# Second edge pass: a third of the one-hot edge tiles built on the Scalar engine instead of the Vector engine

A Trainium2 kernel in raw Bass, reviewed for correctness before it was run.

## The reference

~~~python
import numpy as np
import jax
import jax.numpy as jnp
def _softmax(x, axis=-1):
    return jax.nn.softmax(x, axis=axis)
def _gelu(x):
    return jax.nn.gelu(x, approximate=True)
def _silu(x):
    return jax.nn.silu(x)
def _sigmoid(x):
    return jax.nn.sigmoid(x)
def _layernorm(x, axis=-1, eps=1e-05):
    m = jnp.mean(x, axis=axis, keepdims=True)
    v = jnp.var(x, axis=axis, keepdims=True)
    return (x - m) / jnp.sqrt(v + eps)
def _scatter_add(tgt, idx, src, axis=0):
    return tgt.at[idx].add(src)
def _segment_sum(src, seg, n):
    return jax.ops.segment_sum(src, seg, n)
kernel_name = 'mk_gnn_ffn_d1_gnn_r8_130099'
def setup_inputs(seed: int=0):
    np.random.seed(seed)
    _w = jnp.asarray
    def _rec_inputs():
        import jax
        import jax.numpy as jnp
        _gk = jax.random.key(seed)
        x = -0.0006008 + 1.001 * jax.random.normal(jax.random.fold_in(_gk, 1), (6250, 256), jnp.float32)
        _s = jax.random.randint(jax.random.fold_in(_gk, 2), (50000,), 0, 6250, jnp.int32)
        _d = jax.random.randint(jax.random.fold_in(_gk, 3), (50000,), 0, 6250, jnp.int32)
        _loop = jnp.arange(6250, dtype=jnp.int32)
        src = jnp.concatenate([_s, _d, _loop])
        dst = jnp.concatenate([_d, _s, _loop])
        _o = jnp.argsort(dst, stable=True)
        src = src[_o]
        dst = dst[_o]
        return (x, src, dst)
    x, src, dst = _rec_inputs()
    def _L0_gnn_setup():
        import jax, jax.numpy as jnp
        import numpy as np
        N_NODES = 1250
        N_EDGES = 20000
        D = 256
        P = 2.0
        key = jax.random.key(seed)
        k1, k2, k3, k4 = jax.random.split(key, 4)
        X = jax.random.normal(k1, (N_NODES, D), dtype=jnp.float32)
        edge_index = jax.random.randint(k2, (2, N_EDGES), 0, N_NODES, dtype=jnp.int64)
        scale = 1.0 / np.sqrt(D)
        W_root = jax.random.normal(k3, (D, D), dtype=jnp.float32) * scale
        W_neigh = jax.random.normal(k4, (D, D), dtype=jnp.float32) * scale
        b = jnp.zeros((D,), dtype=jnp.float32)
        return {'X': X, 'edge_index': edge_index, 'W_root': W_root, 'W_neigh': W_neigh, 'b': b}
    _L0_gnn_all = _L0_gnn_setup()
    _L0_gnn_in = {k: v for k, v in _L0_gnn_all.items() if k in ('W_root', 'W_neigh', 'b')}
    del _L0_gnn_all
    def _L0_ffn_setup():
        import jax, jax.numpy as jnp
        import numpy as np
        E, D, H, TOP_K = (6, 256, 256, 2)
        ROUTER_H = D // 2
        key = jax.random.key(seed)
        ks = jax.random.split(key, 12)
        s = 1.0 / np.sqrt(D)
        sh = 1.0 / np.sqrt(H)
        sr = 1.0 / np.sqrt(ROUTER_H)
        return {'features': jax.random.normal(ks[0], (8, 512, D), dtype=jnp.float32), 'router_w1': jax.random.uniform(ks[1], (D, ROUTER_H), jnp.float32, -s, s), 'router_b1': jnp.zeros((ROUTER_H,), jnp.float32), 'router_w2': jax.random.uniform(ks[2], (ROUTER_H, E), jnp.float32, -sr, sr), 'router_b2': jnp.zeros((E,), jnp.float32), 'expert_w1': jax.random.uniform(ks[3], (E, D, H), jnp.float32, -s, s), 'expert_b1': jnp.zeros((E, H), jnp.float32), 'expert_w2': jax.random.uniform(ks[4], (E, H, H), jnp.float32, -sh, sh), 'expert_b2': jnp.zeros((E, H), jnp.float32), 'expert_w3': jax.random.uniform(ks[5], (E, H, D), jnp.float32, -sh, sh), 'expert_b3': jnp.zeros((E, D), jnp.float32)}
    _L0_ffn_all = _L0_ffn_setup()
    _L0_ffn_in = {k: v for k, v in _L0_ffn_all.items() if k in ('router_w1', 'router_b1', 'router_w2', 'router_b2', 'expert_w1', 'expert_b1', 'expert_w2', 'expert_b2', 'expert_w3', 'expert_b3')}
    del _L0_ffn_all
    return {'x': x, 'src': src, 'dst': dst, 'L0_gnn_W_root': _L0_gnn_in['W_root'], 'L0_gnn_W_neigh': _L0_gnn_in['W_neigh'], 'L0_gnn_b': _L0_gnn_in['b'], 'L0_ffn_router_w1': _L0_ffn_in['router_w1'], 'L0_ffn_router_b1': _L0_ffn_in['router_b1'], 'L0_ffn_router_w2': _L0_ffn_in['router_w2'], 'L0_ffn_router_b2': _L0_ffn_in['router_b2'], 'L0_ffn_expert_w1': _L0_ffn_in['expert_w1'], 'L0_ffn_expert_b1': _L0_ffn_in['expert_b1'], 'L0_ffn_expert_w2': _L0_ffn_in['expert_w2'], 'L0_ffn_expert_b2': _L0_ffn_in['expert_b2'], 'L0_ffn_expert_w3': _L0_ffn_in['expert_w3'], 'L0_ffn_expert_b3': _L0_ffn_in['expert_b3']}
def reference(x, src, dst, L0_gnn_W_root, L0_gnn_W_neigh, L0_gnn_b, L0_ffn_router_w1, L0_ffn_router_b1, L0_ffn_router_w2, L0_ffn_router_b2, L0_ffn_expert_w1, L0_ffn_expert_b1, L0_ffn_expert_w2, L0_ffn_expert_b2, L0_ffn_expert_w3, L0_ffn_expert_b3):
    import jax
    import jax.numpy as jnp
    def _L0_gnn_ref(X, edge_index, W_root, W_neigh, b):
        import jax, jax.numpy as jnp
        import numpy as np
        N_NODES = 1250
        N_EDGES = 20000
        D = 256
        P = 2.0
        n = X.shape[0]
        row, col = (edge_index[0], edge_index[1])
        ones = jnp.ones((row.shape[0],), dtype=X.dtype)
        deg = jax.ops.segment_sum(ones, row, num_segments=n)
        denom = jnp.maximum(deg, 1.0)[:, None]
        neigh_sum = jax.ops.segment_sum(X[col], row, num_segments=n)
        neigh_mean = neigh_sum / denom
        H = jax.nn.relu(X @ W_root + neigh_mean @ W_neigh + b)
        diffs = jnp.abs(H[row] - H[col]) ** P
        gg = jax.ops.segment_sum(diffs, row, num_segments=n) / denom
        return jnp.tanh(gg)
    def _L0_ffn_ref(features, router_w1, router_b1, router_w2, router_b2, expert_w1, expert_b1, expert_w2, expert_b2, expert_w3, expert_b3):
        import jax, jax.numpy as jnp
        import numpy as np
        E, D, H, TOP_K = (6, 256, 256, 2)
        ROUTER_H = D // 2
        rh = jax.nn.relu(features @ router_w1 + router_b1)
        expert_logits = jax.nn.softmax(rh @ router_w2 + router_b2, axis=-1)
        top_w, top_i = jax.lax.top_k(expert_logits, TOP_K)
        routing_weights = jax.nn.softmax(top_w, axis=-1)
        h1 = jax.nn.relu(jnp.einsum('bsd,edh->bseh', features, expert_w1) + expert_b1)
        h2 = jax.nn.relu(jnp.einsum('bseh,ehf->bsef', h1, expert_w2) + expert_b2)
        expert_out = jnp.einsum('bsef,efo->bseo', h2, expert_w3) + expert_b3
        sel = jnp.take_along_axis(expert_out, top_i[:, :, :, None], axis=2)
        combined = jnp.sum(sel * routing_weights[..., None], axis=2)
        return combined
    edge_index = jnp.stack([src, dst])
    x = x + _L0_gnn_ref(_layernorm(x, axis=-1), edge_index, L0_gnn_W_root, L0_gnn_W_neigh, L0_gnn_b)
    x = x + _L0_ffn_ref(_layernorm(x, axis=-1)[None], L0_ffn_router_w1, L0_ffn_router_b1, L0_ffn_router_w2, L0_ffn_router_b2, L0_ffn_expert_w1, L0_ffn_expert_b1, L0_ffn_expert_w2, L0_ffn_expert_b2, L0_ffn_expert_w3, L0_ffn_expert_b3)[0]
    return x
_drawn_inputs = setup_inputs
def setup_inputs(seed=0):
    import zlib
    import numpy as np
    out = dict(_drawn_inputs(seed))
    spreads = {'L0_gnn_b': (0.0, 0.1),
     'L0_ffn_router_b1': (0.0, 0.1),
     'L0_ffn_router_b2': (0.0, 0.1),
     'L0_ffn_expert_b1': (0.0, 0.767),
     'L0_ffn_expert_b2': (0.0, 0.325),
     'L0_ffn_expert_b3': (0.0, 0.1)}
    factors = {}
    for name, (base, spread) in spreads.items():
        noise = np.random.default_rng([zlib.crc32(name.encode()), seed]).standard_normal(out[name].shape)
        drawn = base * np.exp(spread * noise) if base else spread * noise
        out[name] = jnp.asarray(drawn.astype(out[name].dtype))
    for name, factor in factors.items():
        out[name] = (out[name] * factor).astype(out[name].dtype)
    return out
~~~

## The kernel before

This version passed the check below.

Parts that the change does not touch are left out, as marked.

~~~python
from contextlib import ExitStack
import concourse.bass as bass
from concourse import mybir
F32 = mybir.dt.float32
F16 = mybir.dt.float16
I32 = mybir.dt.int32
I16 = mybir.dt.int16
U32 = mybir.dt.uint32
ALU = mybir.AluOpType
ACT = mybir.ActivationFunctionType
AX_X = mybir.AxisListType.X
P = 128
EPS = 1e-5
SQUARES = 10
HOTS = 6
BANKS = 4
LAG = 3
OFFS = 8
TOP_PAD = 8
GROUP = 4
ALL_ONE = dict(allow_small_or_imprecise_dtypes=True)
class Count:
# ... lines 23 to 27 left out
def gnn_moe_kernel(nc, x, x_cols, x_cols_last, src, dst, w_root, w_neigh, b_gnn, rw1, rb1, rw2, rb2,
                   ew1, eb1, ew2, eb2, ew3, eb3, out):
    N, D = x.shape
    E = src.shape[0]
    NE, _, HID = ew1.shape
    RH = rw1.shape[1]
    KD = D // P
    KH = HID // P
    NB = -(-N // P)
    LAST = N - (NB - 1) * P
    FULL, TAIL = divmod(E, P)
    T = FULL + (TAIL > 0)
    C = 8
    TC = -(-T // C)
    TW = C * TC
    CC, TH, NB2 = 2 * C, TC // 2, 2 * NB
    R8 = 16
    ROW_BITS, LANE_BITS = 4, 7
    assert 1 << ROW_BITS == R8 and 1 << LANE_BITS == P
    RT = P // R8
    GG = -(-((TH * P + 2 * NB * (R8 - 1)) // R8) // P)
    HI = GG * R8
    UNIT, UNITS = 2, 4
    assert UNIT * UNITS == RT and UNIT == 2
    NT = ((E + NB * (R8 - 1)) // R8 + NB * (UNIT - 1) + RT - UNIT) // RT
    MIX = NB
    PER = (NT - MIX) // MIX
    STEP_ROWS, STEP_COLS = MIX + 1, PER + UNITS
    order = [t for q in range(MIX) for t in (*range(NT - 1 - PER * q, NT - 1 - PER * (q + 1), -1), q)]
    order += range(NT - 1 - PER * MIX, MIX - 1, -1)
    assert len(order) == NT and NT - MIX - PER * MIX <= STEP_COLS
    first = [0]
    for t in order:
        first.append(first[-1] + (UNITS if t < MIX else 1))
    steps = [(g, t, u) for g, t in enumerate(order) for u in (range(UNITS) if t < MIX else (None,))]
    NSTEP = len(steps)
    NTR = -(-NT // R8) * R8
    SPARE_ROW = NTR * RT
    TJ = -(-NT // P)
    W1 = D + 2
    W2 = 2 * D
    CODE = 256
    HALF = 1024
    BIAS = 32768
    KEY_STEP = 64
    LAST_KEY = float(-(-(E + 1) * KEY_STEP // 1000) * 1000)
    assert NB <= KEY_STEP and LAST_KEY + E * KEY_STEP < 1 << 24
    SLOTS = 24
    RING = (16, 12)
    BT = 13
    BY_BN, XSET = 25, 4
    Z_AT, ZR = 6, 8
    MR = 14
    BY_POOL = (0, 3)
    FIRST = 12
    DIGIT = 64
    ROWS_T = TC + 4
    BY_ACT = 8
    PR = 8
    HR, XS = 1, 3
    YB, YG, XR = 4, 6, 4
    SPREAD = 64
    IN_PASS, PIECE = 10, 8
    DENSE, LATE = 1, 2
    AHEAD = 6
    HALVED = 20
    with ExitStack() as ctx:
        def sb(name, shape, dt=F32):
            return ctx.enter_context(nc.sbuf_tensor(name, shape, dt))
        def sem(name):
            return ctx.enter_context(nc.semaphore(name))
        def flat(a):
            return a.rearrange("p c b -> p (c b)")
        xn_table = nc.dram_tensor("xn_table", [NB * P, D], F32, kind="Internal").ap()
        h_table = nc.dram_tensor("h_table", [NB * P, D], F32, kind="Internal").ap()
        SPARE_STEP = -(-C * GG * P // NB)
        edge_list = [nc.dram_tensor(f"edge_list_{i}", [SPARE_ROW + NB * SPARE_STEP + C * GG * P, R8], F32,
                                    kind="Internal").ap() for i in range(2)]
        block_of = nc.dram_tensor("block_of", [1, STEP_ROWS * STEP_COLS], I32, kind="Internal").ap()
        node = sb("node", [P, NB, D])
        big = sb("big", [P, NB * W2])
        assert NB * C * P <= 2 * NB * W2 and ROWS_T <= P
        hot_t = big[:, 0:NB * C * P // 2].bitcast(F16).rearrange("p (b n) -> p b n", b=NB)
        acc = big[:, :]
        arena = sb("arena", [P, SLOTS * W1 + 2 * D])
        assert TC == 2 * TH and TH % BT == 0 and NB2 <= P
        src_i, dst_i = (arena[:, i * TW:(i + 1) * TW].bitcast(I32) for i in range(2))
        pairs = arena[:, 2 * TW:6 * TW].bitcast(F16).rearrange("p (a t q) -> p a t q", a=4, q=2)
# ... lines 116 to 148 left out
        rows2 = arena[:, 0:SLOTS * D].rearrange("p (r w) -> p r w", w=D)
        graph = sb("graph", [P, HOTS * P + NT + NTR + STEP_ROWS * STEP_COLS + 344])
        hot = graph[:, 0:HOTS * P].rearrange("p (r m) -> p r m", m=P)
        idx = graph[:, HOTS * P:HOTS * P + NT].bitcast(U32)
        local = graph[:, HOTS * P + NT:HOTS * P + NT + NTR]
        assert SLOTS * D <= SLOTS * W1 + 2 * D and RING[0] <= SLOTS
        offs = graph[0:1, HOTS * P + NT + NTR:HOTS * P + NT + NTR + STEP_ROWS * STEP_COLS].bitcast(I32)
        iota = sb("iota", [P, P])
        ident = sb("ident", [P, P])
        below = sb("below", [P, P])
        ones = sb("ones", [P, P])
        iota_h = hot[:, 0, 0:P // 2].bitcast(F16)
        rownum = sb("rownum", [P, GG])
# ... lines 162 to 190 left out
        banks = ctx.enter_context(nc.psum_tensor("ps", [P, 8 * 512], F32))
# ... lines 192 to 218 left out
        XAT = -(-taken // D)
# ... lines 220 to 242 left out
        NG = len(groups)
        cut = [0, 8, NG]
        chunks = [range(groups[i][0], groups[j - 1][-1] + 1) for i, j in zip(cut, cut[1:])]
        NS = len(chunks)
        sorted_in = [len(c) for c in chunks[:-1]] + [len(chunks[-1]) - DENSE]
        dense_tiles = [(b, i) for b in range(NB - DENSE, NB) for i in range(NE)]
        ND = len(dense_tiles)
        tiles_in = [(2 * P * n + NE * (P - 1)) // P for n in sorted_in]
        tile0 = [sum(tiles_in[:s]) for s in range(NS + 1)]
        XT = tile0[-1]
        CB, CT = max(len(c) for c in chunks), max(tiles_in)
        assert CT <= P
        W12 = KD * HID + KH * HID + 2 * KH
        REC = W12 + KH * D + D
# ... lines 257 to 279 left out
        NBR = 2 * NE * KH + 1
# ... lines 281 to 287 left out
        shift = carve(NB)
        lane_no = carve(1)
        tok, y_row = (carve(XT, dt=U32) for _ in range(2))
        rec_at = carve(XT, dt=I32)
        chosen = carve(2, NB)
        spot = carve(2, CB)
        lane_of_two, tile_of_two = (carve(2 * CB).bitcast(F16).rearrange("p (c b q) -> p c b q", c=2, q=2) for _ in range(2))
        spot_i, part_i = (carve(2 * CB, dt=I32) for _ in range(2))
        ex = carve(8, NE)
        ex_i = small[:, 2 * GROUP * TOP_PAD:2 * GROUP * TOP_PAD + NE].bitcast(I32)
        dense_gate, dense_part = (carve(DENSE, NE) for _ in range(2))
        carve = carver(graph[:, 0:HOTS * P])
        CTE = CT + CT % 2
        pick = carve(CB, TOP_PAD)
        scal = carve(6, CB)
        tile_hot = graph[:, HOTS * P + NT - PIECE * CTE:HOTS * P + NT].bitcast(F16)
        lane_hot = local[:, NT - PIECE * P // 2:NT].bitcast(F16).rearrange("p (b m) -> p b m", b=PIECE)
        assert all(n % PIECE == 0 for n in sorted_in)
        pieces = [2 * n // PIECE for n in sorted_in]
        piece0 = [sum(pieces[:s]) for s in range(NS)]
        carve = carver(late[:, HR * GROUP * D + GROUP * P:])
        member, total, cumul, place = (carve(NE * CB) for _ in range(4))
        past = carve(CT, NE - 1)
        picked = carve(2, NE * CB)
        carve = carver(arena)
        WR = 3
        wbuf = carve(WR, W12)
        xT = carve(2, KD * P)
        xnT_last = carve(GROUP, KD, P)
        beside_rows = arena[:, (RING[1] + SQUARES) * D:(RING[1] + SQUARES) * D + GROUP * D]
        xnT_pass = beside_rows.rearrange("p (b k m) -> p b k m", b=GROUP, k=KD)
        xg = beside_rows.rearrange("p (r d) -> p r d", r=XR)
        assert XR == GROUP
        tops = mean_of[:, 0:2 * NB].rearrange("p (b c) -> p b c", c=2)
        top4, top4_i = (small[:, i * GROUP * TOP_PAD:(i + 1) * GROUP * TOP_PAD].rearrange("p (b m) -> p b m", m=TOP_PAD)
                        for i in range(2))
        h_again = late[:, 0:HR * GROUP * D].rearrange("p (r b d) -> p r b d", r=HR, b=GROUP)
        row_b3 = late[0:1, GROUP * D + D:GROUP * D + D + NE * D]
        rh = late[:, HR * GROUP * D:HR * GROUP * D + GROUP * P]
        x1 = by_block[:, :, 0:D]
        xn = by_block[:, :, D:W2]
        y_in = by_block[:, 0:YG, D:W2]
        y_out = by_block[:, YG:YG + YB, D:W2]
        h1, h2 = (by_block[:, YG + YB + i:YG + YB + i + 2, D:W2] for i in (0, 2))
        assert YG + YB + 4 <= len(chunks[0]) and KH * P == D
        assert HR * GROUP * D + GROUP * P <= late.shape[1]
        BLOCKS2 = 64
        assert NB <= BLOCKS2 and 2 * BLOCKS2 == P and XT <= P
        y_table = nc.dram_tensor("y_by_token", [4 * BLOCKS2 * P, D], F32, kind="Internal").ap()
# ... lines 337 to 380 left out
        s_kept = sem("sums_of_units_kept")
        s_jump = sem("row_jumps_and_ends_made")
        s_passed = sem("passed_rows_marked")
        s_jumped = sem("row_jumps_summed")
        s_dest = sem("list_rows_made")
        s_scat = [sem(f"rows_scattered_{i}") for i in range(2)]
        s_cleared = sem("sums_cleared_by_dma")
        s_xt = [sem(f"x_columns_in_{i}") for i in range(2)]
        s_xpad = sem("x_pad_set")
        s_seg = sem("blocks_by_rank_and_segments_made")
        s_offs = sem("offsets_moved")
        s_var = sem("variances_and_their_roots_made")
        s_zP = sem("z_product")
        s_z = sem("z_made")
        s_zout = [sem(f"z_rows_written_{i}") for i in range(2)]
        s_lists = [sem(f"list_loaded_{i}") for i in ("even", "odd_first", "odd_rest")]
        s_listT = sem("list_turned")
        s_idx = sem("index_step")
        s_one = sem("ones_set")
        s_row = [sem(f"row_in_{i}") for i in range(max(RING))]
        s_hot = [sem(f"edge_hot_made_{i}") for i in (1, 2)]
        s_sum = [sem(f"tile_summed_{i}") for i in (1, 2)]
        s_add = [sem(f"tile_added_{i}") for i in (1, 2)]
        s_sq = sem("rows_squared")
        s_rP = sem("bias_spread_and_root_products")
        s_rA = sem("bias_and_roots_kept")
        s_pre = sem("h_summed")
        s_h = sem("h_made")
        s_half = sem("degree_terms_kept")
        s_hout = [sem(f"h_rows_written_{i}") for i in range(2)]
        s_hin = [sem(f"h_again_{i}") for i in range(HR)]
        s_xin = [sem(f"x_again_{i}") for i in range(XS)]
        s_u = sem("half_product")
        s_vv = sem("variation_summed")
        s_tanh = sem("variation_tanh")
        s_x1 = sem("x1_made")
        s_stat = sem("x1_stats_made")
        s_rw = sem("router_weights_in")
        s_ew = sem("expert_weights_in")
        s_bT = sem("biases_turned")
        s_pad = sem("route_constants_set")
        s_even = sem("half_width_tables_made")
        s_b3 = sem("last_bias_spread_by_pe")
        s_b3a = sem("last_bias_kept")
        s_ag = sem("route_stat_step")
        s_shift = sem("route_shift_made")
        s_xn2 = sem("route_xn_made")
        s_xnT = sem("route_xn_turned")
        s_xnM = sem("route_xn_moved")
# ... lines 430 to 456 left out
        N_EDGE_DMA = 2 + 2 * (TAIL > 0)
# ... lines 458 to 471 left out
        def sp_edges(e):
# ... lines 473 to 481 left out
            for a in edge_list:
                e.dma_start(a[0:SPARE_ROW, :].rearrange("(p k) a -> p (k a)", p=P), local[:, :]).then_inc(s_zeroed, 16)
            for i in range(bn_sets + 4):
                sp_x_rows(e, i)
# ... lines 486 to 500 left out
            e.dma_start(acc[:, sorting_end:NB * W2 - over].rearrange("p (n w) -> p n w", w=NTR),
                        local.unsqueeze(1).to_broadcast([P, times, NTR])).then_inc(s_cleared, 16)
            e.dma_start(acc[:, NB * W2 - over:NB * W2], local[:, 0:over]).then_inc(s_cleared, 16)
        def sp_x_rows(e, i):
            blocks, at_ = x_sets[i], i % 3 * XSET
# ... lines 506 to 516 left out
        def pool_edges(e):
            e.iota(iota[:, :], [[1, P]], base=0, channel_multiplier=0, **ALL_ONE).then_inc(s_const, 1)
            e.iota(seg_k[:, 0:PER], [[-RT, PER]], base=(NT - 1) * RT, channel_multiplier=-PER * RT,
                   **ALL_ONE).then_inc(s_const, 1)
            e.iota(rownum[:, :], [[P, GG]], base=0, channel_multiplier=1, **ALL_ONE).then_inc(s_const, 1)
            e.memset(ones[:, :], 1.0).then_inc(s_const, 1)
            e.memset(local[:, :], 0.0).then_inc(s_const, 1)
            e.memset(ident[:, :], 0.0).then_inc(s_const, 1)
            e.iota(tie, [[0, 1]], base=0, channel_multiplier=1, **ALL_ONE).then_inc(s_const, 1)
            e.wait_ge(s_const, 7)
            e.affine_select(out=ident[:, :], in_=ident[:, :], compare_op=ALU.not_equal, fill=1.0, base=0,
# ... lines 528 to 538 left out
            e.affine_select(out=to_row[0:TC, NB2 - 1:NB2], in_=to_row[0:TC, NB2 - 1:NB2], compare_op=ALU.is_ge,
                            fill=0.0, base=-TH, pattern=[[0, 1]], channel_multiplier=1).then_inc(s_strip, 1)
            e.iota(minus, [[-1, NB]], base=0, channel_multiplier=0, **ALL_ONE).then_inc(s_minus_b, 1)
            e.memset(earlier[0:ROWS_T, :], 1.0).then_inc(s_earlier, 1)
            e.wait_ge(s_earlier, 1)
# ... lines 544 to 560 left out
            e.affine_select(out=carry, in_=carry, compare_op=ALU.not_equal, fill=1.0, base=-NB, pattern=[[1, NB2]],
                            channel_multiplier=-1).then_inc(s_earlier, 1)
            e.iota(seg_k[:, PER:STEP_COLS], [[UNIT, UNITS]], base=0, channel_multiplier=RT, **ALL_ONE).then_inc(s_earlier, 1)
            e.memset(same, 0.0).then_inc(s_region, 1)
            e.memset(of_half, 1.0).then_inc(s_region, 1)
# ... lines 566 to 580 left out
            for b in range(NB):
                if by_pool(b):
                    e.wait_ge(s_pick, b - MR + 1)
                    e.tensor_scalar(mask[b % MR], bucket_h, float(b), None, ALU.is_equal).then_inc(s_mask, 1)
            e.wait_ge(s_asq, NB - BY_BN)
            e.memset(node[:, NB - 1, :], 0.0).then_inc(s_xpad, 1)
            e.wait_ge(s_pick, NB)
            e.iota(count_h, [[1, GG * P]], base=0, channel_multiplier=0, **ALL_ONE).then_inc(s_region, 1)
            e.iota(far, [[CODE, MIX]], base=0, channel_multiplier=CODE * ((N - MIX) // P), **ALL_ONE).then_inc(s_region, 1)
            for c in range(CC):
                e.wait_ge(s_dest, min(c, C - 1) + 1)
# ... lines 592 to 601 left out
        def pe_edges(e):
# ... lines 603 to 629 left out
            e.wait_ge(s_unit, 2)
            e.matmul(ps[5][0:NB2, 8:8 + NB2], ones[0:NB2, 0:NB2], diag[0:NB2, :], start=True, stop=True).then_inc(s_unit_sum, 1)
            e.wait_ge(s_unit, 5)
            e.matmul(ps[5][0:NB2, 2:4], before_b[0:NB2, :], block_t[0:NB2, 0:2], start=True, stop=True).then_inc(s_unit_sum, 1)
            e.matmul(ps[5][0:NB2, 4:5], before_b[0:NB2, :], ones[0:NB2, 0:1], start=True, stop=True).then_inc(s_unit_sum, 1)
            e.wait_ge(s_earlier, 7)
            for b in range(NB):
# ... lines 637 to 649 left out
            e.wait_ge(s_jump, 5)
            e.matmul(ps[7][:, 0:NB2], ones[0:NB2, :], ends_t[0:NB2, :], start=True, stop=True).then_inc(s_unit_sum, 1)
            e.matmul(ps[7][0:1, P:P + NB], rownum[0:NB, 0:1], at_rank, start=True, stop=True).then_inc(s_unit_sum, 1)
            for k in range(TW // BT):
# ... lines 654 to 709 left out
        def act_edges(e):
# ... lines 711 to 716 left out
            for b in range(NB):
# ... lines 718 to 722 left out
                if not by_pool(b):
                    made += 1
                    if made > 2:
                        e.wait_ge(s_maska, made - 2)
                    e.activation(aside[made % 2], bucket_h, ACT.Abs, bias=minus[:, b:b + 1]).then_inc(s_aside, 1)
                    e.wait_ge(s_aside, made)
                    if b >= MR:
                        e.wait_ge(s_pick, b - MR + 1)
                    e.activation(mask[b % MR], aside[made % 2], ACT.Relu, bias=ones[:, 0:1], scale=-1.0).then_inc(s_maska, 1)
            for i in range(bn_sets + 3, len(x_sets)):
                act_stats(e, i)
            e.wait_ge(s_code, 1)
            for k in range(TW // BT):
# ... lines 736 to 740 left out
                for u in range(BY_ACT):
                    e.activation(hot_col[:, r, u, 0, :], is_col[:, r, u, :], ACT.Copy,
                                 scale=code_f[:, t0 + u:t0 + u + 1]).then_inc(s_hcola, 1)
                if t == 1 and c:
                    act_low(e, c - 1)
# ... lines 746 to 748 left out
        def act_stats(e, i):
# ... lines 750 to 756 left out
            e.wait_ge(s_asum, sums)
            e.activation(mv[:, b0:b0 + n, 0], stats[:, b0:b0 + n, 0], ACT.Copy, scale=-1.0 / D).then_inc(s_asum, 1)
            e.wait_ge(s_asum, sums + 1)
            for b in blocks:
                row = x_rows[:, x_slot[b], :]
                e.activation(row, row, ACT.Square, bias=mv[:, b, 0:1], accum_out=stats[:, b, 1:2]).then_inc(s_asq, 1)
        def act_centred(e):
            e.wait_ge(s_unit_sum, 2)
            for k in range(KD):
                e.activation(both[:, :, k, :], ps[k].rearrange("p (m n) -> p m n", m=2), ACT.Copy).then_inc(s_wca, 1)
        def act_z(e, b):
# ... lines 768 to 771 left out
            e.wait_ge(s_zP, b + 1)
            e.activation(z_rows[:, b % ZR, :], ps[2 + b % 2][:, 0:D], ACT.Copy, scale=rstd[:, b:b + 1]).then_inc(s_z, 1)
        def z_written(i):
            return s_zout[i % 2], 16 * (i // 2 + 1)
# ... lines 776 to 780 left out
        def dve_edges(e):
            e.memset(src_i[:, FULL:TW], NB * P).then_inc(s_pads, 1)
            e.memset(dst_i[:, FULL:TW], 0).then_inc(s_pads, 1)
            e.wait_ge(s_const, 1)
            e.tensor_copy(iota_h, iota[:, :]).then_inc(s_wide, 1)
            e.wait_ge(s_edges, 16 * N_EDGE_DMA)
            e.tensor_scalar(bucket_i, src_i, 7, None, ALU.logical_shift_right).then_inc(s_bucket, 1)
# ... lines 788 to 793 left out
            for b in range(NB):
                e.tensor_scalar(hot_t[0:TC, b, :], bucket_t[0:TC, :], float(b), None, ALU.is_equal).then_inc(s_hot_t, 1)
                if b % 4 == 3:
                    dve_stat(e, b // 4)
# ... lines 798 to 879 left out
            for b in range(NB):
                if by_pool(b):
                    e.wait_ge(s_mask, sum(1 for a in range(b + 1) if by_pool(a)))
                else:
                    e.wait_ge(s_maska, sum(1 for a in range(b + 1) if not by_pool(a)))
                e.wait_ge(s_pref, 2 * b + 2)
                if b >= 2:
# ... lines 887 to 902 left out
            e.tensor_scalar(ends_t[0:NB2, :], ident[0:NB2, 0:NB2], end_of, None, ALU.mult).then_inc(s_jump, 1)
            e.tensor_scalar(at_rank, iota[0:NB, 0:NB], block_t[0:NB, 4:5], None, ALU.is_equal).then_inc(s_jump, 1)
            e.tensor_copy(code_f, high[:, :, 0]).then_inc(s_code, 1)
            e.wait_ge(s_wide, 1)
            for k in range(TW // BT):
# ... lines 908 to 912 left out
                e.tensor_tensor(paired(is_col[:, r, :, :]), counted(BT, HI), across(col_of, t0, BT, HI),
                                ALU.is_equal).then_inc(s_iscol, 1)
                if k >= 2:
                    e.wait_ge(s_sorted, k - 1)
                e.tensor_tensor(paired(hot_lane[:, r, :, :]), counted(BT, P), across(lane_of, t0, BT, P),
                                ALU.is_equal).then_inc(s_hlane, 1)
                e.wait_ge(s_iscol, k + 1)
                for i, part, u in ((0, high, BY_ACT), (1, low, 0)):
# ... lines 921 to 1059 left out
        def sp_list(e, i, a, z):
# ... lines 1061 to 1064 left out
            if z > whole:
                e.dma_start(loaded_tiles[0:rest, i, whole, :], tiles_of[i][whole * P:NT, :]).then_inc(came, 16)
        def dve_rsqrt(e, b0, n, made=s_v):
            var, guess, part = (nsc[:, i, b0:b0 + n] for i in range(3))
            e.tensor_scalar(guess.bitcast(I32), var.bitcast(I32), 1, None, ALU.logical_shift_right).then_inc(s_v, 1)
# ... lines 1070 to 1072 left out
            for shift_by, factor in ((5.0, 1.0), (0.5625, -0.5 * 0.375 ** 3)):
# ... lines 1074 to 1082 left out
                e.scalar_tensor_tensor(out_, part, shift_by, guess, ALU.add, ALU.mult).then_inc(
                    s_v if factor == 1.0 else made, 1)
            if made is s_v:
                e.wait_ge(s_v, v.up())
        def dve_stat(e, b):
# ... lines 1088 to 1111 left out
        def dve_index(e, a, z):
# ... lines 1113 to 1119 left out
            if a:
                e.wait_ge(s_region, 12)
                e.tensor_copy(aside_t, ci[:, 0:MIX]).then_inc(s_v, 1)
                e.wait_ge(s_v, v.up())
                e.scalar_tensor_tensor(aside_t, aside_t, 0.0, far, ALU.is_equal, ALU.mult).then_inc(s_v, 1)
                e.wait_ge(s_v, v.up())
                e.tensor_tensor(ci[:, 0:MIX], ci[:, 0:MIX], aside_t, ALU.add).then_inc(s_v, 1)
                e.wait_ge(s_v, v.up())
            e.tensor_scalar(idx[:, from_:to_], ci[:, from_:to_].bitcast(U32), 8, None, ALU.logical_shift_right).then_inc(s_idx, 1)
            e.tensor_scalar(cl[:, from_:to_], ci[:, from_:to_], CODE - 1, None, ALU.bitwise_and).then_inc(s_v, 1)
            e.wait_ge(s_v, v.up())
            e.tensor_scalar(local[:, from_:to_], cl[:, from_:to_], -1.0, None, ALU.add).then_inc(s_v, 1)
            v.up()
        STRIDE, ROOT_AT = 6, 4
        def beside(g):
            b, at_ = divmod(g, STRIDE)
            return b if at_ == ROOT_AT and b < NB else None
        kept_at = {first[g + 1] + LAG + 1: beside(g) for g in range(NT) if beside(g) is not None}
        assert max(kept_at) < NSTEP
        assert RING[1] + SQUARES <= SLOTS and BANKS == LAG + 1 <= HOTS
        def slot_of(k, i):
            return k % RING[i]
        def landed(k, i):
            slot = slot_of(k, i)
            earlier_pass = len(range(slot, NT, RING[0])) if i else 0
            return s_row[slot], 16 * (earlier_pass + k // RING[i] + 1)
        def pool_pass(e, i):
            table = (xn_table, h_table)[i]
            if i == 0:
                e.wait_ge(s_idx, 1)
                e.wait_ge(*z_written(len(z_sets) - 2))
                e.wait_ge(*z_written(len(z_sets) - 1))
            else:
                for h in range(2):
                    e.wait_ge(s_hout[h], h_written(NG - 1 - (NG - 1 - h) % 2))
            for g, t in enumerate(order):
                slot = slot_of(g, i)
                if g >= RING[i]:
                    e.wait_ge(s_sum[i], first[g - RING[i] + 1])
                if i == 0 and t < whole * P and min(order[0:g]) >= whole * P:
                    e.wait_ge(s_idx, 2)
                row = rows2[:, slot, :] if i else rows1[:, slot, 0:D]
                e.indirect_dma_start(out=row, out_offset=None, in_=table,
                                     in_offset=bass.IndirectOffsetOnAxis(ap=idx[:, t:t + 1], axis=0)
                                     ).then_inc(s_row[slot], 16)
                if i and g == HALVED:
                    e.wait_ge(s_pre, NB)
                    e.iota(lane_no, [[0, 1]], base=0, channel_multiplier=1, **ALL_ONE).then_inc(s_pad, 1)
                    e.memset(logits, -1e30).then_inc(s_pad, 1)
        def act_pass_1(e):
            e.wait_ge(s_rP, 1)
            e.activation(bias_all, ps[6][:, 0:D], ACT.Copy).then_inc(s_rA, 1)
            for b in range(NB):
                row = pre[:, b % PR, :]
                e.wait_ge(s_pre, b + 1)
                e.activation(row, row, ACT.Relu).then_inc(s_h, 1)
                e.wait_ge(s_h, b + 1)
                e.activation(by_block[:, b, 0:D], row, ACT.Copy, scale=deg[:, b:b + 1]).then_inc(s_half, 1)
        def act_pass_2(e):
            for g in range(NT):
                slot, sq = slot_of(g, 1), RING[1] + g % SQUARES
                e.wait_ge(*landed(g, 1))
                if g >= SQUARES:
                    e.wait_ge(s_sum[1], first[g - SQUARES + 1])
                e.activation(rows2[:, sq, :], rows2[:, slot, :], ACT.Square).then_inc(s_sq, 1)
                if g == SPREAD:
                    act_spread(e)
                for stage in beside_act.get(g, ()):
                    act_stage(e, *stage)
        def pe_pass(e, i):
            width = (W1, W2)[i]
            for s, (g, t, u) in enumerate(steps):
                slot, sq = slot_of(g, i), RING[1] + g % SQUARES
                part = slice(0, P) if u is None else slice(u * P // UNITS, (u + 1) * P // UNITS)
                moving, out_ = rows1[part, slot, :], ps[s % BANKS][:, 0:width]
                if u:
                    if s >= BANKS:
                        e.wait_ge(s_add[i], s - BANKS + 1)
                else:
                    e.wait_ge(s_hot[i], g + 1)
                if i:
                    moving = rows2[part, slot:sq + 1:sq - slot, :]
                    out_ = out_.rearrange("p (a w) -> p a w", a=2)
                e.matmul(out_, hot[part, g % HOTS, :], moving, start=True, stop=True).then_inc(s_sum[i], 1)
                if s + 1 == first[g + 1]:
                    if i and g == SPREAD:
                        pe_spread(e)
                    if i:
                        for stage in beside_pe.get(g, ()):
                            pe_stage(e, *stage)
                    if i == 0 and beside(g) is not None:
                        pe_root(e, beside(g))
        def dve_places(a):
            z = min(NSTEP, a + OFFS)
            _, places = nc.values_load_multi_w_load_instructions(
                offs[0:1, a:z], engines=[mybir.EngineType.DVE], min_val=0, max_val=(NB - 1) * W2,
                skip_runtime_bounds_check_because="the block's number was limited to NB - 1")
            return dict(zip(range(a, z), places))
        def dve_pass(e, i):
            width = (W1, W2)[i]
            if i:
                e.wait_ge(s_half, NB)
            else:
                e.wait_ge(s_offs, 32)
            place = dve_places(0)
            for s in range(NSTEP + LAG):
                if i == 0 and s in kept_at:
                    dve_root(e, kept_at[s])
                if i == 0:
                    for stage in h_at.get(s, ()):
                        dve_h(e, *stage)
                elif s < NSTEP and not steps[s][2]:
                    for stage in beside_dve.get(steps[s][0], ()):
                        dve_stage(e, *stage)
                a = s - LAG
                if a >= 0 and a % OFFS == 0 and a + OFFS < NSTEP:
                    place.update(dve_places(a + OFFS))
                if s < NSTEP and not steps[s][2]:
                    g, t, _ = steps[s]
                    if i:
                        e.wait_ge(s_sq, g + 1)
                    else:
                        e.wait_ge(*landed(g, 0))
                    e.tensor_scalar(hot[:, g % HOTS, :], iota[:, :], local[:, t:t + 1], None,
                                    ALU.is_equal).then_inc(s_hot[i], 1)
                if a >= 0:
                    if a:
                        e.wait_ge(s_add[i], a)
                    block = acc[:, bass.ds(place.pop(a), width)]
                    e.tensor_tensor(block, ps[a % BANKS][:, 0:width], block, ALU.add)._wait_ge(
                        s_sum[i], a + 1).then_inc(s_add[i], 1)
        def pe_root(e, b):
            if b == 0:
                e.matmul(ps[6][:, 0:D], ones[0:1, :], bg[:, :], start=True, stop=True).then_inc(s_rP, 1)
            if b >= 2:
                e.wait_ge(s_rA, b)
            for k in range(KD):
                m = e.matmul(ps[4 + b % 2][:, 0:D], x_turned[:, b, k, :], wg[:, k, :], start=(k == 0), stop=(k == KD - 1))
            m.then_inc(s_rP, 1)
        def dve_root(e, b):
            if b == 0:
                e.wait_ge(s_rA, 1)
            e.wait_ge(s_rP, b + 2)
            e.scalar_tensor_tensor(node[:, b, :], ps[4 + b % 2][:, 0:D], rstd[:, b:b + 1], bias_all, ALU.mult,
                                   ALU.add).then_inc(s_rA, 1)
        position = {t: g for g, t in enumerate(order)}
        most_whole = (E + (NB - 1) * (R8 - 1)) // P
        def complete_at(r):
            if r == NB - 1:
# ... lines 1269 to 1273 left out
        for g, ranks in enumerate(groups):
            h_from = max(h_from, first[complete_at(ranks[-1]) + 1] + LAG)
            stages = [(g, "degree"), (g, "divisor"), (g, "inverse"), *((g, "sum", r) for r in ranks)]
            if h_from + 2 * len(stages) < NSTEP + LAG:
# ... lines 1278 to 1285 left out
        def dve_h(e, g, stage, r=None):
            b0, z = groups[g][0], groups[g][-1] + 1
            if stage == "degree":
                e.wait_ge(s_add[0], first[complete_at(z - 1) + 1])
                e.tensor_copy(deg[:, b0:z], by_block[:, b0:z, D]).then_inc(s_v, 1)
                v.up()
# ... lines 1292 to 1485 left out
        N_EW = 16 * (1 + 3 * NE)
# ... lines 1487 to 1734 left out
        def dve_sort(e, s, step):
# ... lines 1736 to 1759 left out
            elif step == 2:
# ... lines 1761 to 1763 left out
                for c in range(2):
                    e.tensor_tensor(is_[c], iota[:, 0:NE].unsqueeze(2).to_broadcast(by_expert),
                                    chosen[:, c, b0:b0 + n].unsqueeze(1).to_broadcast(by_expert),
                                    ALU.is_equal).then_inc(s_v, 1)
                e.wait_ge(s_v, v.up(2))
                e.tensor_tensor(mem, is_[0], is_[1], ALU.add).then_inc(s_som, 1)
# ... lines 1770 to 1856 left out
        def dve_tiles(e, s, q):
# ... lines 1858 to 1866 left out
            e.tensor_tensor(pairs_, iota_e[:, 0:nte].rearrange("p (m q) -> p m q", q=2).unsqueeze(1).to_broadcast(wide),
                            tile_of_two[:, c, i:i + PIECE, :].unsqueeze(2).to_broadcast(wide), ALU.is_equal).then_inc(s_v, 1)
            e.wait_ge(s_v, v.up())
            e.tensor_scalar(lanes, blocks_, lane_no, None, ALU.mult).then_inc(s_v, 1)
# ... lines 1871 to 1874 left out
        def dve_lanes(e, s, q):
# ... lines 1876 to 1878 left out
            e.tensor_tensor(lane_hot.rearrange("p n (m q) -> p n m q", q=2),
                            iota_e[:, :].rearrange("p (m q) -> p m q", q=2).unsqueeze(1).to_broadcast(wide),
                            lane_of_two[:, c, i:i + PIECE, :].unsqueeze(2).to_broadcast(wide),
                            ALU.is_equal).then_inc(s_lhot, 1)
        def dve_dense_gates(e):
            shape = [P, DENSE, NE]
            for c, out_ in enumerate((dense_gate, dense_part)):
                e.tensor_tensor(out_, iota[:, 0:NE].unsqueeze(1).to_broadcast(shape),
                                chosen[:, c, NB - DENSE:NB].unsqueeze(2).to_broadcast(shape), ALU.is_equal).then_inc(s_v, 1)
            e.wait_ge(s_v, v.up(2))
            for c, out_ in enumerate((dense_gate, dense_part)):
# ... lines 1890 to 1896 left out
        def act_stage(e, stage, n, *step):
            if stage == "tanh":
                e.wait_ge(s_vv, n + 1)
                for b in pair_of(n, step[0]):
                    e.activation(x1[:, b, :], x1[:, b, :], ACT.Tanh, scale=rden[:, b:b + 1]).then_inc(s_tanh, 1)
            elif stage == "norm":
                e.wait_ge(s_shift, span_no[n] + 1)
                for b in pair_of(n, step[0]):
                    e.activation(xn[:, b, :], x1[:, b, :], ACT.Identity, bias=shift[:, b:b + 1],
                                 scale=rstd[:, b:b + 1]).then_inc(s_xn2, 1)
            elif stage == "flip":
                m = len(pair_of(n, step[0]))
# ... lines 1909 to 1953 left out
        def act_spread(e):
            e.activation(iota_e[:, :], iota[:, :], ACT.Copy).then_inc(s_even, 1)
            for c in range(2):
                e.activation(block_two[:, c, :, :], iota[:, 0:NB].unsqueeze(2).to_broadcast([P, NB, 2]),
                             ACT.Copy, bias=float((2 + c) * BLOCKS2)).then_inc(s_even, 1)
            e.wait_ge(s_bT, 1)
            e.activation(bias_cols, ps[5][:, 0:NBR], ACT.Copy).then_inc(s_b3a, 1)
# ... lines 1961 to 1970 left out
        def act_route(e, g, step):
            blocks = groups[g]
            n = len(blocks)
            if step == 3:
                e.wait_ge(s_rh, g + 1)
                if g:
                    e.wait_ge(s_lg, g)
                e.activation(rh[:, 0:n * P], ps[5][:, 0:n * P], ACT.Relu, bias=br1).then_inc(s_rha, 1)
        def pe_stage(e, stage, n, *step):
            if stage == "flip":
# ... lines 1981 to 2031 left out
        def pe_spread(e):
            e.wait_ge(s_rw, 96)
            e.transpose(ps[5][:, 0:NBR], bias_rows, ident[0:NBR, 0:NBR]).then_inc(s_bT, 1)
            e.matmul(ps[4][:, 0:NE], ones[0:1, :], row_b2, start=True, stop=True).then_inc(s_b3, 1)
            e.wait_ge(s_ew, N_EW)
            for i in range(NE):
# ... lines 2038 to 2127 left out
_INS = ["x", "x_cols", "x_cols_last", "src", "dst", "L0_gnn_W_root", "L0_gnn_W_neigh", "L0_gnn_b", "L0_ffn_router_w1", "L0_ffn_router_b1",
        "L0_ffn_router_w2", "L0_ffn_router_b2", "L0_ffn_expert_w1", "L0_ffn_expert_b1", "L0_ffn_expert_w2",
        "L0_ffn_expert_b2", "L0_ffn_expert_w3", "L0_ffn_expert_b3"]
def kernel(**inputs):
# ... lines 2132 to 2141 left out
    for name in _INS:
        a = np.ascontiguousarray(inputs[name])
        arrays[f"in_{name}"] = a
        args.append(nc.dram_tensor(f"in_{name}", a.shape, mybir.dt.from_np(a.dtype), kind="ExternalInput").ap())
    args.append(nc.dram_tensor("result", arrays["in_x"].shape, F32, kind="ExternalOutput").ap())
# ... lines 2147 to 2150 left out
~~~

## The change

The second pass over the edges builds one one-hot matrix per tile, and until now the Vector engine built all of them beside its additions. From the seventh tile on, every third one-hot of that pass now comes from the Scalar engine as `Relu(1 - Abs(local - iota))`, through a scratch row block `column_off`. A new semaphore `s_hot_a` counts the two Scalar steps, and `hot_made` tells the Tensor engine which semaphore and value to wait for. The aim is to take load off the Vector engine in the longest loop.

~~~diff
--- before.py
+++ after.py
@@ -87,8 +87,9 @@
     HR, XS = 1, 3
     YB, YG, XR = 4, 6, 4
     SPREAD = 64
     IN_PASS, PIECE = 10, 8
+    HOT_EVERY = 3
     DENSE, LATE = 1, 2
     AHEAD = 6
     HALVED = 20
     with ExitStack() as ctx:
@@ -308,8 +309,9 @@
         carve = carver(late[:, HR * GROUP * D + GROUP * P:])
         member, total, cumul, place = (carve(NE * CB) for _ in range(4))
         past = carve(CT, NE - 1)
         picked = carve(2, NE * CB)
+        column_off = carve(P)
         carve = carver(arena)
         WR = 3
         wbuf = carve(WR, W12)
         xT = carve(2, KD * P)
@@ -401,8 +403,9 @@
         s_hot = [sem(f"edge_hot_made_{i}") for i in (1, 2)]
         s_sum = [sem(f"tile_summed_{i}") for i in (1, 2)]
         s_add = [sem(f"tile_added_{i}") for i in (1, 2)]
         s_sq = sem("rows_squared")
+        s_hot_a = sem("edge_hot_made_by_act")
         s_rP = sem("bias_spread_and_root_products")
         s_rA = sem("bias_and_roots_kept")
         s_pre = sem("h_summed")
         s_h = sem("h_made")
@@ -1142,8 +1145,15 @@
         def landed(k, i):
             slot = slot_of(k, i)
             earlier_pass = len(range(slot, NT, RING[0])) if i else 0
             return s_row[slot], 16 * (earlier_pass + k // RING[i] + 1)
+        def hot_by_act(g):
+            return g >= HOTS and g % HOT_EVERY == HOT_EVERY - 1
+        def hot_made(g, i):
+            by_act = [a for a in range(g + 1) if i and hot_by_act(a)]
+            if i and hot_by_act(g):
+                return s_hot_a, 2 * len(by_act)
+            return s_hot[i], g + 1 - len(by_act)
         def pool_pass(e, i):
             table = (xn_table, h_table)[i]
             if i == 0:
                 e.wait_ge(s_idx, 1)
@@ -1181,8 +1191,16 @@
                 e.wait_ge(*landed(g, 1))
                 if g >= SQUARES:
                     e.wait_ge(s_sum[1], first[g - SQUARES + 1])
                 e.activation(rows2[:, sq, :], rows2[:, slot, :], ACT.Square).then_inc(s_sq, 1)
+                if hot_by_act(g):
+                    made = hot_made(g, 1)[1]
+                    e.wait_ge(s_sum[1], first[g - HOTS + 1])
+                    e.activation(column_off, iota[:, :], ACT.Abs, bias=local[:, order[g]:order[g] + 1],
+                                 scale=-1.0).then_inc(s_hot_a, 1)
+                    e.wait_ge(s_hot_a, made - 1)
+                    e.wait_ge(s_sq, g + 1)
+                    e.activation(hot[:, g % HOTS, :], column_off, ACT.Relu, bias=ones[:, 0:1], scale=-1.0).then_inc(s_hot_a, 1)
                 if g == SPREAD:
                     act_spread(e)
                 for stage in beside_act.get(g, ()):
                     act_stage(e, *stage)
@@ -1195,9 +1213,9 @@
                 if u:
                     if s >= BANKS:
                         e.wait_ge(s_add[i], s - BANKS + 1)
                 else:
-                    e.wait_ge(s_hot[i], g + 1)
+                    e.wait_ge(*hot_made(g, i))
                 if i:
                     moving = rows2[part, slot:sq + 1:sq - slot, :]
                     out_ = out_.rearrange("p (a w) -> p a w", a=2)
                 e.matmul(out_, hot[part, g % HOTS, :], moving, start=True, stop=True).then_inc(s_sum[i], 1)
@@ -1239,10 +1257,11 @@
                     if i:
                         e.wait_ge(s_sq, g + 1)
                     else:
                         e.wait_ge(*landed(g, 0))
-                    e.tensor_scalar(hot[:, g % HOTS, :], iota[:, :], local[:, t:t + 1], None,
-                                    ALU.is_equal).then_inc(s_hot[i], 1)
+                    if not (i and hot_by_act(g)):
+                        e.tensor_scalar(hot[:, g % HOTS, :], iota[:, :], local[:, t:t + 1], None,
+                                        ALU.is_equal).then_inc(s_hot[i], 1)
                 if a >= 0:
                     if a:
                         e.wait_ge(s_add[i], a)
                     block = acc[:, bass.ds(place.pop(a), width)]
~~~

## The check

The check is the build for the chip, then a run in the instruction-level simulator with its race detector on. The run must end, and the outputs must be finite and agree with the reference within bounds. The ways it can end:

A. it passes
B. a data race: two accesses to the same memory (SBUF, PSUM or DRAM) that nothing orders, a PSUM bank conflict among them
C. a semaphore race: a wait that different increments can meet, or an increment or clear that is not ordered with a wait and can change what the wait sees
D. deadlock or hang: instructions wait on each other for ever, whether the build finds the cycle, the simulator stops, or the run times out
E. NaN or inf turns up in an output or on the way
F. wrong values: finite, but they differ from the reference by more than the check allows
G. a read of memory that was never written or still holds another tile's data, or an access out of bounds
H. the build refuses the kernel: no space, an operand or instruction that the hardware rules do not allow, or a check of the builder such as low-precision accumulation
I. the chip stops the program with an error

## The review, before the run

**Numerics.** `Abs` with `bias=local`, `scale=-1.0` gives |local - j|. `Relu` with bias 1 and scale -1 then gives 1 where they are equal and 0 elsewhere. For padding, `local` is -1, so the distance is at least 1 and the row is all zero, as with `is_equal`. The values are small integers and exact. `act_edges` already builds its masks with the same pair.

**Counts.** The tiles are g = 8, 11, 14, and so on. For the n-th one, Abs brings `s_hot_a` to 2n-1 and Relu to 2n. The wait `made - 1` sits between the two, and the Tensor engine waits for 2n. For Vector tiles, `g + 1 - len(by_act)` matches the skipped increments. Pass 1 is unchanged because `hot_made` tests `i`.

**Hot slots.** g % 6 is 2 or 5. `wait_ge(s_sum[1], first[g - HOTS + 1])` covers all matmuls of tile g-6, the slot's last reader. Tiles 2 and 5 came from the Vector engine, and that same wait orders them. Safe.

**Rows and squares.** The Tensor engine used to learn of Square(g) through the Vector engine's `s_sq` wait. The new `e.wait_ge(s_sq, g + 1)` before Relu restores that chain, and the gathered row follows through `landed`. Safe.

**`column_off`.** With CB = 32 and CT = 69 the carve puts it at about columns 3033 to 3161 of `late`, past `picked` and past `row_b3`, which ends at 2816. The size of `late` is not visible. Abs(g) rewrites it after Relu(g-3) with no explicit wait. The engine is a strict FIFO with Squares in between, so this is a small doubt.

**`local`.** `lane_hot` overlays its tail, and the Scalar engine is now a reader too. The Vector engine's `s_sq` waits keep it behind all but the latest Scalar reads, and the columns in use late in the pass are low ones. Probably safe.

**Deadlock.** At the hot of a Scalar tile the Scalar engine may now lead by six tiles where ten were allowed. Tile g-6 needs earlier squares, hots and Vector additions, and no cycle is visible.

**PSUM banks, the doubtful place.** Step s writes `ps[s % BANKS]` with BANKS = 4. It must follow the Vector addition of step s-4, which reads that bank. Only unit steps with nonzero `u` state this: `e.wait_ge(s_add[i], s - BANKS + 1)`. Every other step got it implicitly from `s_hot`. In iteration s the Vector engine makes the hot first and adds a = s-3 afterwards, so hot(s) follows add(s-4) in program order. The assertion `BANKS == LAG + 1` records that dependence.

For a Scalar tile the wait is now on `s_hot_a`. The Scalar chain waits on `landed`, `s_sum`, `s_sq` and its own semaphore, and none of these shows that add(s-4) ran.

Take g = 8. The first 16 tiles have one step each, so s = 8 and the bank is `ps[0]`. The previous Tensor wait, for tile 7, is `s_hot[1] >= 8`. The Vector engine makes that hot at iteration 7 and only then issues add(4), which reads `ps[0]`. So hot(7) proves add(3) and not add(4). The Scalar engine can have hot(8) ready early, since it needs only `s_sum >= 3`. Matmul 8 then writes `ps[0]` with nothing ordering it after add(4).

Stages placed beside the loop do not supply that edge at g = 8 in any code shown. A unit tile just before a Scalar tile does not help either, because its last step only waits for add(s-5). The gap recurs at Scalar tiles throughout the pass.

On the real timeline, matmul 7 may usually hide the window, but that is no ordering. The Trainium skill's PSUM page says that two engines on the same bank and quadrant at once raise a collision error. The race detector should report the matmul write against the Vector read. The missing line is a wait on `s_add[i]` for `s - BANKS + 1` on Scalar tiles as well.

The Tensor wait `e.wait_ge(*hot_made(g, i))` deserves the least trust.

Chances: A 8%, B 81%, C 2%, D 3%, E 1%, F 2%, G 1%, H 2%, I 0%.

Forecast: B

## The result

The version failed with a data race.

~~~text
PsumBankConflict: PSUM bank conflict (core 0): PE WRITE(ps) and the earlier DVE READ(ps) both use PSUM bank 0, partitions 0-31, and nothing orders them: the earlier instruction is DVE instruction #2571 and engine PE is only synchronized with DVE instructions through #2570. Two engines may not access one 2048-byte PSUM bank within the same 32-partition quadrant at the same time, reads included and whether or not their bytes overlap (here partitions 0-127 on DVE and 0-127 on PE): the bank is one single-ported RAM per partition and the hardware does not arbitrate. On trn2 the NEFF runs to completion and NRT reports TRAINIUM_NC_ERROR_TYPE_PSUM_COLLISION (NRT_EXEC_COMPLETED_WITH_ERR, code 1004), a colliding read can return corrupted data and a colliding Activation or DVE write is mostly dropped; measured for every pairing of a PE write, an Activation read or write and a DVE read or write in one block, clean across quadrants and across banks. Order the two with a semaphore wait, or put them on different banks. (neuron-cc's scheduler fences such pairs, in a pass concourse does not run; Tile serializes the accesses to each PSUM bank.)
Prior Instruction I-24151 : DVE TensorTensor wait:S[tile_summed_2]>=5 out=[dt.float32@big_set:R[DVE_tmp_24154][[25088, 128], [1, 512]]] in=[dt.float32@ps_set:[[4096, 128], [1, 512]], dt.float32@big_set:R[DVE_tmp_24154][[25088, 128], [1, 512]]] op=AluOpType.add  update:S[tile_added_2]++1
Current Instruction I-6236 :  PE Matmult wait:S[edge_hot_made_by_act]>=2 out=[dt.float32@ps_set:[[4096, 128], [1, 512]]] in=[dt.float32@arena_set+2048:[[6704, 128], [3072, 2], [1, 256]], dt.float32@graph_set+256:[[3802, 128], [1, 128]]] start_tensor_calc=True stop_tensor_calc=True tile_size=(128, 128) tile_position=(0, 0)  update:S[tile_summed_2]++1
~~~

## The repair

A later version passed the same check. Against the failing version:

~~~diff
--- before.py
+++ after.py
@@ -1189,18 +1189,20 @@
             for g in range(NT):
                 slot, sq = slot_of(g, 1), RING[1] + g % SQUARES
                 e.wait_ge(*landed(g, 1))
                 if g >= SQUARES:
                     e.wait_ge(s_sum[1], first[g - SQUARES + 1])
                 e.activation(rows2[:, sq, :], rows2[:, slot, :], ACT.Square).then_inc(s_sq, 1)
                 if hot_by_act(g):
                     made = hot_made(g, 1)[1]
                     e.wait_ge(s_sum[1], first[g - HOTS + 1])
+                    if made > 2:
+                        e.wait_ge(s_hot_a, made - 2)
                     e.activation(column_off, iota[:, :], ACT.Abs, bias=local[:, order[g]:order[g] + 1],
                                  scale=-1.0).then_inc(s_hot_a, 1)
                     e.wait_ge(s_hot_a, made - 1)
                     e.wait_ge(s_sq, g + 1)
                     e.activation(hot[:, g % HOTS, :], column_off, ACT.Relu, bias=ones[:, 0:1], scale=-1.0).then_inc(s_hot_a, 1)
                 if g == SPREAD:
                     act_spread(e)
                 for stage in beside_act.get(g, ()):
                     act_stage(e, *stage)
@@ -1209,18 +1211,20 @@
             for s, (g, t, u) in enumerate(steps):
                 slot, sq = slot_of(g, i), RING[1] + g % SQUARES
                 part = slice(0, P) if u is None else slice(u * P // UNITS, (u + 1) * P // UNITS)
                 moving, out_ = rows1[part, slot, :], ps[s % BANKS][:, 0:width]
                 if u:
                     if s >= BANKS:
                         e.wait_ge(s_add[i], s - BANKS + 1)
                 else:
                     e.wait_ge(*hot_made(g, i))
+                    if i and hot_by_act(g):
+                        e.wait_ge(s_add[1], s - BANKS + 1)
                 if i:
                     moving = rows2[part, slot:sq + 1:sq - slot, :]
                     out_ = out_.rearrange("p (a w) -> p a w", a=2)
                 e.matmul(out_, hot[part, g % HOTS, :], moving, start=True, stop=True).then_inc(s_sum[i], 1)
                 if s + 1 == first[g + 1]:
                     if i and g == SPREAD:
                         pe_spread(e)
                     if i:
                         for stage in beside_pe.get(g, ()):
~~~

## Which parts matter

Each of these was run through the same check:

- only the part of the repair at lines 1198 to 1198 (from `e.activation(column_off, iota[:, :], ACT.Abs, bias=local[:, order[g]:o`) of the failing version: failed with a data race, as before
- only the part of the repair at lines 1218 to 1218 (from `if i:`) of the failing version: failed with a data race ("RaceCondition: Single-core race (core 0) / WRITE(late) without proper synchronization with prior op READ(late) which is Activation instruction #815, but this WRITE is only synchronized with Activation instructions through #814. / Prior Instruction I-38315 : ACT Activation wait:S[rows_squared]>=9 out=[dt.float32@graph_set+256:[[3802, 128], [1, 128]]] in=[dt.float32@late_set+3033:[[3328, 128], [1, 128]], dt.float32@ones_set:[[128, 128], [1, 1]], -1, 0] func=ActivationFunctionType.Relu  update:S[edge_hot_made_by_act]++1")

## Why

The fault lies in one changed wait of `pe_pass` and one missing wait in `act_pass_2`. The tool stopped at the first.

**The PSUM bank.** Step `s` writes `ps[s % BANKS]` with `BANKS = 4`, so it must follow the Vector addition of step s-4. Only steps with nonzero `u` say so, by `e.wait_ge(s_add[i], s - BANKS + 1)`. The other steps waited for `s_hot[i]`, and that carried the order. In iteration `s` of `dve_pass` the hot is made first, and addition `a = s - LAG` with `LAG = 3` comes after it. So hot(s) follows addition s-4, and `BANKS == LAG + 1` is what makes this fit.

The change lets some tiles wait by `e.wait_ge(*hot_made(g, i))` on `s_hot_a`. The Scalar chain behind it waits for landed rows, `s_sum`, `s_sq` and its own counter. None of these shows that addition s-4 has read the bank.

The numbers fit the message. With E = 106250 and NB = 49, NT is 842 and PER is 16, so the first 16 tiles have one step each and g = 8 is s = 8. It is the first Scalar tile and waits for `2 * len(by_act)` = 2, the printed `S[edge_hot_made_by_act]>=2`. Its bank is 8 % 4 = 0. The Vector addition waits for `S[tile_summed_2]>=5`, so a + 1 = 5 and a = 4, also bank 0. The latest Vector fact the Tensor engine holds is hot(7), made in iteration 7 just before addition 4. That agrees with "synchronized with DVE instructions through #2570" while the addition is #2571.

**The scratch.** `column_off` is one buffer. Abs of a Scalar tile overwrites it after Relu of the Scalar tile three earlier has read it, and no wait in the code of the Scalar tile orders the two. With the bank repaired alone, the detector reports this. The prior read is at `late_set+3033`, by an ACT instruction that waits for `rows_squared>=9`, so g + 1 = 9: Relu of tile 8. The next writer in the code is Abs of tile 11. Its `s_sum[1]` wait is only `first[6]` = 6, and matmul 8 is the ninth increment. The current instruction is not printed, so naming Abs(11) is an inference.

**The repair.** Two pieces act on two races.

- `if i and hot_by_act(g): e.wait_ge(s_add[1], s - BANKS + 1)` asks for 5 at s = 8, which is addition 4 complete. This restores the lost order.
- `if made > 2: e.wait_ge(s_hot_a, made - 2)` makes Abs wait until the preceding Scalar tile's Relu has finished. The first tile needs no wait.

The runs decide. The Scalar wait alone fails with a data race as before. The Tensor wait alone fails with the race on `late`. Both together pass. Each adds a real semaphore order, so each cures what it touches. The formula, the counts in `hot_made` and the `s_sum` wait for the hot slot stand unchanged in the version that passed.

**Not settled.** Which other Scalar tiles the tool would report is not shown, because it stops at the first. Whether the engines would overlap at tile 8 in real time is also not shown.

## On a chip

The bank fault can do harm on a chip: the Trainium skill's PSUM page says that a Tensor write and a Vector read of one bank and quadrant at the same time raise a collision error (status 1004) and that the read mostly returns wrong data. By the code, a matmul that runs wholly before the addition would replace the sum not yet read; whether the timing brings either about is not run. For the reuse of `column_off` nothing shown measures harm between Scalar instructions with others in between.

## The review in hindsight

The forecast B and its cause were right. The deciding step was to ask what the old wait on `s_hot` had carried besides the hot itself, then to count the first Scalar tile: "So hot(7) proves add(3) and not add(4)." The tool names the same pair, bank 0 and the addition that waits for five summed tiles. The computed place of `column_off`, 3033, was also exact.

There is one real flaw. The review saw "Abs(g) rewrites it after Relu(g-3) with no explicit wait" and then called it "a small doubt" because "The engine is a strict FIFO with Squares in between". That took issue order for an order the detector accepts. The run with the Tensor wait alone shows it is a second data race.

The code gave the hint beforehand. The existing masks in `act_edges` are built by the same Abs and Relu pair on the same engine, with two `aside` buffers, and still have `if made > 2: e.wait_ge(s_maska, made - 2)` before Abs writes again. The review cited that pair for its arithmetic and did not compare its waits.

## What to carry to other kernels

When a producer moves to another engine, list everything its old semaphore proved to the consumer through program order, not just that the product exists; here it also proved that a PSUM bank had been read. An assertion such as `BANKS == LAG + 1` can mark an order that some steps state in no wait of their own. A scratch buffer written and read by one engine still needs a wait or an explicit drain before it is written again: here the detector did not take the Scalar engine's issue order for one. After finding one race, keep looking, for the tool stops at the first.
